# A change to a kernel

A Trainium2 kernel in raw Bass. Each change is traced through the code before it is run; then its result is given, and at the end why.

## The inputs

The reference program's inputs, by name, type and shape:

~~~text
x: float32 [1250, 512]
src: int32 [40000]
dst: int32 [40000]
edge_attr_128: float32 [40000, 128]
edge_weight: float32 [40000]
L0_gnn_wc: float32 [512, 512]
L0_gnn_wn: float32 [512, 512]
L0_gnn_bias: float32 [512]
L1_gnn_Wq: float32 [2, 512, 512]
L1_gnn_bq: float32 [2, 512]
L1_gnn_Wk: float32 [2, 512, 512]
L1_gnn_Wv: float32 [2, 512, 512]
L1_gnn_Wo: float32 [2, 512, 512]
L1_gnn_bo: float32 [2, 512]
L1_gnn_W1: float32 [2, 256, 512]
L1_gnn_b1: float32 [2, 256]
L1_gnn_W2: float32 [2, 512, 256]
L1_gnn_b2: float32 [2, 512]
L1_gnn_g1: float32 [2, 512]
L1_gnn_beta1: float32 [2, 512]
L1_gnn_g2: float32 [2, 512]
L1_gnn_beta2: float32 [2, 512]
L1_gnn_ln_g: float32 [512]
L1_gnn_ln_b: float32 [512]
L2_gnn_W: float32 [512, 512]
L2_gnn_b: float32 [512]
L3_gnn_W_edge: float32 [128, 512]
L3_gnn_b_edge: float32 [512]
L3_gnn_eps: float32 []
L3_gnn_W1: float32 [512, 1024]
L3_gnn_b1: float32 [1024]
L3_gnn_g1: float32 [1024]
L3_gnn_be1: float32 [1024]
L3_gnn_W2: float32 [1024, 512]
L3_gnn_b2: float32 [512]
L3_gnn_g2: float32 [512]
L3_gnn_be2: float32 [512]
L3_gnn_gA: float32 [512]
L3_gnn_bA: float32 [512]
L3_gnn_M1: float32 [512, 1024]
L3_gnn_M2: float32 [1024, 512]
L3_gnn_gB: float32 [512]
L3_gnn_bB: float32 [512]
~~~

## The kernel

This version passes the check below. Parts that the changes do not touch are left out, as marked.

~~~python
import collections
import concourse.bass as bass
from concourse import mybir
F32 = mybir.dt.float32
F32R = mybir.dt.float32r
F16 = mybir.dt.float16
BF16 = mybir.dt.bfloat16
I32 = mybir.dt.int32
U32 = mybir.dt.uint32
U16 = mybir.dt.uint16
ALU = mybir.AluOpType
ACT = mybir.ActivationFunctionType
# ... lines 13 to 15 left out
D = 512
# ... lines 17 to 45 left out
NEVER = -2.0 ** 100
# ... lines 47 to 70 left out
class Norm:
    def __init__(self, nc, r, name, n, pieces=3):
        self.n = n
        self.pieces = r.take(name + "_pieces", [P, n, pieces, 6], F32)
        self.mean_var = r.take(name + "_mean_var", [P, n, 2], F32)
        self.var, self.dev = r.take(name + "_var", [P, n], F32), r.take(name + "_dev", [P, n], F32)
    def stats(self, dve, me, b, *rows):
# ... lines 78 to 80 left out
        me.mark(dve.bn_aggr(self.mean_var[:, b, :], self.pieces[:, b, 0:len(rows), :]))
    def variance(self, dve, me, ready, first=0, end=None):
        dve.wait_ge(me.sem, me.n)
        dve.tensor_scalar(self.var[:, first:end], self.mean_var[:, first:end, 1], EPS, None, ALU.add).then_inc(ready, 1)
    def invert(self, dve, me, first=0, end=None):
        me.then(dve.reciprocal(self.dev[:, first:end], self.dev[:, first:end]))
    def affine(self, dve, me, b, rows, gain, shift):
        me.then(dve.scalar_tensor_tensor(rows, rows, self.mean_var[:, b, 0:1], gain, ALU.subtract, ALU.mult))
        return dve.scalar_tensor_tensor(rows, rows, self.dev[:, b:b + 1], shift, ALU.mult, ALU.add)
    def apply(self, dve, b, rows):
        return dve.tensor_scalar(rows, rows, self.mean_var[:, b, 0:1], self.dev[:, b:b + 1], ALU.subtract, ALU.mult)
# ... lines 92 to 155 left out
def sort_edges(nc, k, a):
    S = nc.alloc_semaphore
# ... lines 158 to 213 left out
    with nc.Block() as block:
# ... lines 215 to 487 left out
        def _(act):
# ... lines 489 to 504 left out
            for c in range(PE_COLS):
# ... lines 506 to 509 left out
                for q, part in BY_ACT[c % 2]:
                    last = act.activation(col_part[0:EP, u, q, :], col_hot[0:EP, u, :], ACT.Copy, scale=part(k, ew_high, ew_low, c))
# ... lines 512 to 518 left out
            for i in range(CLEARED - BY_DVE_LAST - BY_POOL):
                act.activation(acc_c[:, i, :], k.node_row[:, 0:512], ACT.Copy, scale=0.0)
# ... lines 521 to 542 left out
def edge_matrices(nc, k, features):
    S = nc.alloc_semaphore
# ... lines 545 to 555 left out
    with nc.Block() as block:
# ... lines 557 to 608 left out
        def _(act):
            with act.Fori(0, NPAIR // 2) as i:
                for u in range(2):
# ... lines 612 to 615 left out
                    for j in range(GT):
                        for q in range(2):
                            last = act.activation(hot_rest[:, u, j, q, :], hot_dst[:, u, :, j], ACT.Copy, scale=k.slot_w[:, 1 + q, bass.ds(tile0 + j, 1)])
# ... lines 619 to 640 left out
        S = nc.alloc_semaphore
# ... lines 642 to 666 left out
def layer0(nc, k, a, following):
    S = nc.alloc_semaphore
# ... lines 669 to 692 left out
    norm = Norm(nc, after_weights, "norm0", NB)
# ... lines 694 to 699 left out
    with nc.Block() as block:
# ... lines 701 to 762 left out
        def _(act):
# ... lines 764 to 776 left out
            for s in range(NB):
# ... lines 778 to 783 left out
                act.activation(k.log_counts[:, s, :], k.acc_c[:, s, :], ACT.Relu, bias=never[:], scale=NEVER).then_inc(absent, 1)
# ... lines 785 to 791 left out
            act.sqrt(norm.dev[:], norm.var[:]).then_inc(dev_ready, 1)
# ... lines 793 to 804 left out
        def _(dve):
# ... lines 806 to 825 left out
            for s in range(NB):
# ... lines 827 to 830 left out
                norm.stats(dve, me, s, y[:, s, :])
            norm.variance(dve, me, var_ready)
            dve.wait_ge(dev_ready, 1)
            norm.invert(dve, me)
            for b in range(NB):
                norm.apply(dve, b, y[:, b, :]).then_inc(x1_ready, 1)
# ... lines 837 to 883 left out
    S = at.sem
# ... lines 885 to 934 left out
        o, (first, wide) = n % 12 // 3, EVEN[n % 3]
# ... lines 936 to 965 left out
        before = n - AHEAD_Q
# ... lines 967 to 982 left out
def project_scalar(act, k, at):
    act.wait_ge(at.bq_scaled, 1)
    for n in range(12):
# ... lines 986 to 988 left out
        first, wide = EVEN[n % 3]
        act.activation(at.whole[:, n // 3 % 2, first:first + wide], k.bank[:, Q_RING[n % AHEAD_Q], 0:wide], ACT.Identity,
                       bias=at.bq[:, n // 3:n // 3 + 1], scale=DH ** -0.5).then_inc(at.q_copied, 1)
# ... lines 992 to 997 left out
        first, wide = EVEN[n % 3]
# ... lines 999 to 1044 left out
def attend(nc, k, a, l, at, features):
    S = at.sem
# ... lines 1047 to 1071 left out
    UNITS = 2
# ... lines 1073 to 1083 left out
    with nc.Block() as block:
# ... lines 1085 to 1106 left out
        def _(pe):
# ... lines 1108 to 1128 left out
            def unit_free(item):
                i = turn_of[item]
                if i >= UNITS:
                    kind, n, u = turns[i - UNITS]
                    pe.wait_ge(low_made if kind == "p" else inv_copied, 2 * n + u + 1)
# ... lines 1134 to 1172 left out
        def _(act):
            def exp(n):
# ... lines 1175 to 1178 left out
                act.activation(rows, rows, ACT.Exp, bias=bound[:, n % 4:n % 4 + 1], scale=-1.0,
# ... lines 1180 to 1211 left out
        def _(dve):
            me = Steps(nc, dve, at.sem("attend_dve"))
            def take(n):
# ... lines 1215 to 1218 left out
                dve.tensor_tensor_reduce(out=thirds(p[:, n % AHEAD, :]), in0=k.bank[:, 0:3, 0:THIRD], in1=thirds(k.log_counts[:, n % NB, :]),
                                         scale=-1.0, scalar=-NEVER / 2, op0=ALU.add, op1=ALU.min, accum_out=bound[:, n % 4:n % 4 + 1]).then_inc(taken, 1)
# ... lines 1221 to 1255 left out
def finish_layer(nc, k, a, l, at, following, entry):
    S = at.sem
# ... lines 1258 to 1270 left out
    norm = Norm(nc, r, "bn", KC)
    scale, shift = r.take("bn_scale", [P, KC], F32), r.take("bn_shift", [P, KC], F32)
# ... lines 1273 to 1283 left out
    with nc.Block() as block:
# ... lines 1285 to 1388 left out
        def _(act):
# ... lines 1390 to 1395 left out
            def root(turn, o):
                act.wait_ge(var_ready, turn * KC + o + 1)
                act.sqrt(norm.dev[:, o:o + 1], norm.var[:, o:o + 1]).then_inc(dev_ready, 1)
            def apply(turn, o):
                act.wait_ge(affine_ready, turn * KC + o + 1)
                x = k.x1t[:, o, 0:W3E]
                if not turn:
                    act.activation(x_parts[0][:, o, 0:W3E], x, ACT.Identity, bias=shift[:, o:o + 1], scale=scale[:, o:o + 1]).then_inc(x_part_made, 1)
                    act.wait_ge(x_part_made, o + 1)
                act.activation(x, x, ACT.Identity, bias=shift[:, o:o + 1], scale=scale[:, o:o + 1]).then_inc(x_ready if turn else x_full_made, 1)
# ... lines 1406 to 1425 left out
            for o in range(KC):
# ... lines 1427 to 1429 left out
                if following:
                    act.wait_ge(affine_ready, o + 1)
                    for first, wide in PIECES if o == KC - 1 else ((0, NP),):
                        x = k.x1t[:, o, first:min(first + wide, W3)]
                        act.activation(following.x_high[:, o, first:min(first + wide, W3)], x, ACT.Identity,
                                       bias=shift[:, o:o + 1], scale=scale[:, o:o + 1]).then_inc(following.x_high_made, 1)
                        act.wait_ge(following.x_high_made, o + 1 if first == 0 else o + (2 if first == PIECES[1][0] else 3))
                        act.activation(x, x, ACT.Identity, bias=shift[:, o:o + 1], scale=scale[:, o:o + 1]).then_inc(following.x_full_made, 1)
# ... lines 1438 to 1440 left out
        def _(dve):
# ... lines 1442 to 1446 left out
            def add_and_norm(done, added, bias, gain, beta, turn, ring):
                def normalise(o):
                    dve.wait_ge(dev_ready, turn * KC + o + 1)
                    norm.invert(dve, me, o, o + 1)
                    me.then(dve.tensor_tensor(scale[:, o:o + 1], norm.dev[:, o:o + 1], at.vec[:, gain + o:gain + o + 1], ALU.mult))
                    me.then(dve.tensor_tensor(shift[:, o:o + 1], norm.mean_var[:, o, 0:1], scale[:, o:o + 1], ALU.mult))
# ... lines 1453 to 1457 left out
                    dve.tensor_scalar(k.x1t[:, o, 0:W3], k.x1t[:, o, 0:W3], scale[:, o:o + 1], shift[:, o:o + 1], ALU.mult, ALU.add).then_inc(x_ready, 1)
# ... lines 1459 to 1466 left out
                for n in range(3 * KC):
# ... lines 1468 to 1474 left out
                    if n % 3 == 2:
                        dve.wait_ge(added, n + 1)
                        norm.stats(dve, me, o, *(k.x1t[:, o, c:min(c + wide, N)] for c, wide in EVEN))
                        norm.variance(dve, me, var_ready, o, o + 1)
# ... lines 1479 to 1507 left out
def layer_state(nc, k, a, l):
# ... lines 1509 to 1534 left out
    def load_tiles(sp, h):
        u, pair = h % 2, h // 2
        rows = slice(DH * u, DH * (u + 1))
        for j, (to, kind) in enumerate(((at.keys[0:DH, u, :], 2), (at.keys[DH:P, u, :], 3),
                                        (at.queries[0:DH, u, :], 0), (at.queries[DH:P, u, :], 0),
                                        (at.queries_low[0:DH, u, :], 1), (at.queries_low[DH:P, u, :], 1))):
            sp.dma_start(to.bitcast(F32), k.qk_dram[kind, pair, rows, :]).then_inc(at.loaded[u][j], 16)
# ... lines 1542 to 1569 left out
    S = nc.alloc_semaphore
# ... lines 1571 to 1586 left out
    S = nc.alloc_semaphore
# ... lines 1588 to 1596 left out
    for n, (first, end) in enumerate(BATCHES):
# ... lines 1598 to 1600 left out
def layer2(nc, k, a, messages, entry):
    S = nc.alloc_semaphore
# ... lines 1603 to 1620 left out
    norms = [Norm(nc, r, f"norm2{j}", NB) for j in range(3)]
    offset = r.take("l2_offset", [P, NB], F32)
    last_batches = ((0, 4), (4, 6), (6, 8), (8, 9), (9, NB))
    x = k.x3
# ... lines 1625 to 1628 left out
    with nc.Block() as block:
# ... lines 1630 to 1693 left out
        def _(act):
# ... lines 1695 to 1698 left out
            def root(j, n):
                first, end = (NORM_BATCHES, NORM_BATCHES, last_batches)[j][n]
                act.wait_ge(var_ready, 2 * n + j + 1 if j < 2 else 2 * len(NORM_BATCHES) + n + 1)
                act.sqrt(norms[j].dev[:, first:end], norms[j].var[:, first:end]).then_inc(dev_ready, 1)
            def apply(n):
                act.wait_ge(offset_ready, n + 1)
                for b in range(*NORM_BATCHES[n]):
                    act.activation(z[:, b, :], z[:, b, :], ACT.Identity, bias=offset[:, b:b + 1], scale=norms[1].dev[:, b:b + 1]).then_inc(x2_ready, 1)
# ... lines 1707 to 1709 left out
            def scale_rows(b):
                act.wait_ge(h_done, b + 1)
                act.activation(h[:, b, :], k.bank[:, 4 + b % 2, :], ACT.Copy, scale=dinv[:, b:b + 1]).then_inc(h_scaled, 1)
                act.activation(h_high[:, b, :], k.bank[:, 4 + b % 2, :], ACT.Copy, scale=dinv[:, b:b + 1]).then_inc(h_high_made, 1)
# ... lines 1714 to 1746 left out
        def _(dve):
# ... lines 1748 to 1751 left out
            for n, (first, end) in enumerate(NORM_BATCHES):
                for b in range(first, end):
                    dve.wait_ge(z_copied, b + 1)
                    norms[0].stats(dve, me, b, z[:, b, :])
                norms[0].variance(dve, me, var_ready, first, end)
# ... lines 1757 to 1762 left out
                norms[0].invert(dve, me, first, end)
                for b in range(first, end):
                    dve.wait_ge(x1b_ready, b + 1)
                    me.then(norms[0].affine(dve, me, b, z[:, b, :], gain[:], entry.x1[:, b, :]))
                    norms[1].stats(dve, me, b, z[:, b, :])
                norms[1].variance(dve, me, var_ready, first, end)
                dve.wait_ge(dev_ready, 2 * n + 2)
                norms[1].invert(dve, me, first, end)
                dve.scalar_tensor_tensor(offset[:, first:end], norms[1].mean_var[:, first:end, 0], -1.0, norms[1].dev[:, first:end],
# ... lines 1772 to 1789 left out
            for n, (first, end) in enumerate(last_batches):
                for b in range(first, end):
# ... lines 1792 to 1799 left out
                    norms[2].stats(dve, me, b, x[:, b, :])
                norms[2].variance(dve, me, var_ready, first, end)
                dve.wait_ge(dev_ready, 2 * len(NORM_BATCHES) + n + 1)
                norms[2].invert(dve, me, first, end)
                for b in range(first, end):
                    norms[2].apply(dve, b, x[:, b, :]).then_inc(x3_ready, 1)
# ... lines 1806 to 1812 left out
def edge_messages(nc, k, a, messages):
    S = nc.alloc_semaphore
# ... lines 1815 to 1828 left out
    with nc.Block() as block:
# ... lines 1830 to 1901 left out
        def _(act):
# ... lines 1903 to 1912 left out
            def apart_from(g, u, j):
                act.activation(distance[:, u, j, :], k.row128f[:], ACT.Abs, bias=k.slot_dst[:, bass.ds(g * GT + j, 1)], scale=-1.0).then_inc(apart, 1)
            def relu(i, u, first=False, last=False, rest=None):
# ... lines 1916 to 1918 left out
                for j in range(GT):
                    act.wait_ge(added_x, g * GT + 2 * GT + j + 1)
                    act.activation(whole[:] if is_whole(u, j) else high[:, u, j, :], msg[:, j, :], ACT.Relu).then_inc(relu_done, 1)
                    if j == 0:
                        act.wait_ge(apart, g * GT + GT)
                        act.activation(hot[:, u], distance[:, u], ACT.Relu, bias=one[:], scale=-1.0).then_inc(hot_ready, 1)
# ... lines 1925 to 1948 left out
        def _(dve):
# ... lines 1950 to 1977 left out
            dve.tensor_scalar(agg, k.x3[:].rearrange("p b f -> p (b f)"), messages.one_eps[:], None, ALU.mult).then_inc(agg_added, 2)
# ... lines 1979 to 1992 left out
    S = nc.alloc_semaphore
# ... lines 1994 to 2004 left out
def widen(nc, k, a, narrow):
    S = nc.alloc_semaphore
# ... lines 2007 to 2010 left out
    var_ready, dev_ready, scaled, turned_z, gelu_high, gelu_low = (
# ... lines 2012 to 2017 left out
    norm = Norm(nc, r, "norm31", NB)
# ... lines 2019 to 2027 left out
    with nc.Block() as block:
# ... lines 2029 to 2054 left out
        def _(pe):
# ... lines 2056 to 2076 left out
            for item in plan:
# ... lines 2078 to 2085 left out
                else:
# ... lines 2087 to 2089 left out
                    pe.wait_ge(scaled, end)
# ... lines 2091 to 2097 left out
        def _(act):
# ... lines 2099 to 2105 left out
            for n, (batch, c) in enumerate(turns):
                first, end = BATCHES[batch]
                if c == 0:
                    act.wait_ge(var_ready, batch + 1)
                    act.sqrt(norm.dev[:, first:end], norm.var[:, first:end]).then_inc(dev_ready, 1)
                act.wait_ge(turned_z, n + 1)
                if n >= 2:
                    act.wait_ge(gelu_low, n - 1)
                wide_of = (end - first) * P
                act.activation(gelu[:, n % 2, 0:wide_of], k.bank[:, n % 4, 0:wide_of], ACT.Gelu, bias=vec[:, 2 * KC + c:2 * KC + c + 1], scale=vec[:, c:c + 1])
                act.activation(k.wide_t[:, first:end, 0, c, :], k.bank[:, n % 4, 0:wide_of].rearrange("p (b n) -> p b n", n=P), ACT.Gelu,
                               bias=vec[:, 2 * KC + c:2 * KC + c + 1], scale=vec[:, c:c + 1]).then_inc(gelu_high, 1)
        @block.vector
        def _(dve):
            me = Steps(nc, dve, "widen_dve")
            for b in range(NB):
                dve.wait_ge(h_high, b + 1)
                dve.tensor_tensor(k.wide_t[:, b, 1, 0:KC, :], k.bank[:, b % 4, :].rearrange("p (c n) -> p c n", c=KC),
                                  k.wide_t[:, b, 0, 0:KC, :].bitcast(F32), ALU.subtract).then_inc(h_low, 1)
                if b in (5, 9):
                    c = b // 4 * 2 - 1
                    dve.wait_ge(w_high, c + 1)
                    dve.tensor_tensor(w[:, 1, c, :], raw[:, c, :], w[:, 0, c, :].bitcast(F32), ALU.subtract).then_inc(w_low[1], 1)
            dve.wait_ge(vec_turned, 1)
            dve.tensor_copy(vec[:], k.bank[:, 7, 0:4 * KC]).then_inc(vec_copied, 1)
            dve.wait_ge(bias_loaded, 16)
            def lower(n):
                batch, c = turns[n]
                first, end = BATCHES[batch]
                dve.wait_ge(gelu_high, n + 1)
                dve.tensor_tensor(k.wide_t[:, first:end, 1, c, :], gelu[:, n % 2, 0:(end - first) * P].rearrange("p (b n) -> p b n", n=P),
                                  k.wide_t[:, first:end, 0, c, :].bitcast(F32), ALU.subtract).then_inc(gelu_low, 1)
            def normalise(batch):
                first, end = BATCHES[batch]
                dve.wait_ge(dev_ready, batch + 1)
                norm.invert(dve, me, first, end)
                for j in range(first, end):
                    norm.apply(dve, j, wide[:, j, :]).then_inc(scaled, 1)
            n, batch = 0, 0
            for item in plan:
                if item[0] == "turn":
                    lower(n)
                    n += 1
                    if n == 2 * KC * batch and batch == len(BATCHES) - 1:
                        normalise(batch)
                    continue
                b = item[1]
                dve.wait_ge(wide_done, b + 1)
                dve.tensor_tensor(wide[:, b, :].rearrange("p (o n) -> p o n", o=2), k.bank[:, 4 + 2 * (b % 2):6 + 2 * (b % 2), :],
                                  bias[:].rearrange("p (o n) -> p o n", o=2), ALU.add).then_inc(wide_added, 1)
                dve.wait_ge(wide_added, b + 1)
                norm.stats(dve, me, b, wide[:, b, 0:D], wide[:, b, D:D2])
                first, end = BATCHES[batch]
                if b == end - 1:
                    norm.variance(dve, me, var_ready, first, end)
                    if batch < len(BATCHES) - 1:
                        normalise(batch)
                        batch += 1
            dve.wait_ge(narrow.bias_summed, 1)
            dve.tensor_copy(narrow.m1_bias[:], k.bank[:, 4, 0:2 * KC]).then_inc(narrow.bias_copied, 1)
            dve.wait_ge(narrow.bias_copied, 1)
def finish_model(nc, k, a, out, narrow):
    S = nc.alloc_semaphore
    w, w_high, w_low = narrow.w, narrow.w_high, narrow.w_low
    m1_raw, m1_high, m1_low = narrow.m1_raw, S("m1_high"), S("m1_low")
    m2_loaded, m2_high, m2_low = [S(f"m2_loaded{j}") for j in range(KC)], S("m2_high"), S("m2_low")
    rows_loaded, last_rows_loaded = S("rows32_loaded"), S("last_rows_loaded")
    done, added, scaled, gelu_done, x3_added, result = [[S(f"{name}{w}") for w in "ab"] for name in
                                                        ("narrow_done_", "narrow_added_", "n_scaled_", "n_gelu_", "n_x3_added_", "n_result_")]
    var_ready, dev_ready = [[S(f"{name}{w}") for w in "ab"] for name in ("n_var_ready_", "n_dev_ready_")]
    affine_rows_loaded, offset_ready = S("affine_rows_loaded"), S("n_offset_ready")
    h_turned, h_high, h_low, m_done, gelu_high, gelu_low = S("ha_turned"), S("ha_high"), S("ha_low"), S("m_done"), S("m_gelu_high"), S("m_gelu_low")
    stored = S("out_stored")
    NPIECES = 2 * KC
    FIRST, SECOND = ((0, 2), (2, 4), (4, 6), (6, 8), (8, NB)), ((0, 2), (2, 4), (4, 6), (6, 8), (8, 9), (9, NB))
    r = Region(nc, k.wide_end + 4 * 2 * 2 * KC * D, narrow.end)
    m1_at = r.at
    m1 = r.take("m1_w", [P, 2, KC, D2], F32R)
    gelu = r.take("m_gelu", [P, 2, 512], F32)
    rows_at = r.at
    rows = [r.take(f"row32_{j}", [P, D], F32) for j in range(3)]
    r.at = rows_at + 4 * (NB - 8) * 2 * KC * P
    rows_end = r.at
# ... lines 2189 to 2196 stand in the diff
    gain_b, shift_b = (Region(nc, m1_at + 4 * D * j, m1_at + 4 * D * (j + 1)).take(f"row32_{n}_b", [P, D], F32) for j, n in enumerate(("gain", "beta")))
    WB = 4 * 2 * 2 * KC * P
    m2_raw = narrow.raw
    ht = [Region(nc, k.agg_end + 4 * WB, k.agg_end + 6 * WB).take("ha_t0", [P, 4, 2, KC, P], F32R),
          Region(nc, k.agg_end + 8 * WB, k.agg_end + 10 * WB).take("ha_t1", [P, 4, 2, KC, P], F32R),
          Region(nc, rows_at, rows_end).take("ha_t2", [P, NB - 8, 2, KC, P], F32R)]
    y = k.agg
    def turned_rows(b):
        return ht[b // 4][:, b % 4]
    pieces = [(batch, o) for batch in range(len(BATCHES)) for o in range(NPIECES)]
    TURNS, RING = (2, 3), (4, 5, 6, 7, 0, 1)
    last_banks = TURNS + RING
    FIRST_TURNS = TURNS + RING[4:6]
    LATE = 8
    assert len(pieces) % len(RING) == 0
    def turn_bank(b):
        return FIRST_TURNS[b] if b < len(FIRST_TURNS) else TURNS[b % 2]
    order = [("first", 0), ("first", 1), ("second", 0), ("second", 1)]
    order += [("turn", b) for b in range(4)]
    order += [("first", 2), ("first", 3), ("second", 2), ("second", 3)]
    order += [("turn", b) for b in range(4, 8)]
    order += [("first", 4)] + [("piece", n) for n in range(4)] + [("second", 4)] + [("piece", n) for n in range(4, 7)]
    order += [("turn", 8), ("piece", 7), ("turn", 9)]
    tensor_order = [("piece", 0), ("turn", 4), ("turn", 5), ("piece", 1), ("turn", 6), ("turn", 7)] + [("piece", n) for n in range(2, 10)]
    tensor_order += [("turn", 8), ("piece", 10), ("turn", 9)] + [("piece", n) for n in range(11, len(pieces))]
    for n in range(8, len(pieces)):
        order.append(("piece", n))
        if n - 8 < NB:
            order.append(("gain", n - 8))
    step_of = {item: n for n, item in enumerate([item for item in order if item[0] in ("first", "second")])}
    last_steps = [("first", 0)]
    for n in range(1, len(SECOND)):
        last_steps += [("first", n), ("second", n - 1)]
    last_steps.append(("second", len(SECOND) - 1))
    with nc.Block() as block:
        @block.sync
        def _(sp):
            def load(to, matrix, j, sem):
                sp.dma_start(to[:, 2 * j:2 * j + 2, :], matrix[2 * j * P:2 * (j + 1) * P, :].rearrange("(c p) n -> p c n", p=P)).then_inc(sem, 16)
            for row, v in zip(rows, (a.L3_gnn_b2, a.L3_gnn_g2, a.L3_gnn_be2)):
                sp.dma_start(row[:], row_of(v)).then_inc(rows_loaded, 16)
            for row, v in ((gain_a, a.L3_gnn_gA), (shift_a, a.L3_gnn_bA)):
                sp.dma_start(row[:], row_of(v)).then_inc(affine_rows_loaded, 16)
            sp.wait_ge(done[0], NB)
            for j in range(KC):
                load(m2_raw, a.L3_gnn_M2, j, m2_loaded[j])
            sp.wait_ge(m_done, len(pieces))
            for row, v in ((gain_b, a.L3_gnn_gB), (shift_b, a.L3_gnn_bB)):
                sp.dma_start(row[:], row_of(v)).then_inc(last_rows_loaded, 16)
            for b in range(NB):
                sp.wait_ge(result[1], b + 1)
                n = last_rows(b)
                sp.dma_start(out[b * P:b * P + n, :], y[0:n, b, :]).then_inc(stored, 16)
            sp.wait_ge(stored, 16 * NB)
        @block.gpsimd
        def _(pool):
            for b in range(NB):
                pool.wait_ge(gelu_done[0], b + 1)
                pool.tensor_tensor(y[:, b, :], y[:, b, :], k.x3[:, b, :], ALU.add).then_inc(x3_added[0], 1)
            for j in range(KC):
                pool.wait_ge(m2_high, j + 1)
                pool.tensor_tensor(w[:, 1, 2 * j:2 * j + 2, :], m2_raw[:, 2 * j:2 * j + 2, :], w[:, 0, 2 * j:2 * j + 2, :].bitcast(F32), ALU.subtract).then_inc(m2_low, 1)
            pool.wait_ge(last_rows_loaded, 32)
# ... lines 2260 to 2265 stand in the diff
                exact(pe, k.bank[:, bank, :], lambda q, c: k.wide_t[:, b, q, c, :], lambda q, c: w[:, q, c, :], range(2 * KC),
                      arrive).then_inc(done[which], 1)
            def turn(b):
                pe.wait_ge(result[0], b + 1)
                if b < len(FIRST_TURNS):
                    pe.wait_ge(added[0], len(FIRST_TURNS))
                else:
                    pe.wait_ge(h_low, b - 1 if b >= 6 else b - 3)
                for c in range(KC):
                    t = pe.transpose(k.bank[:, turn_bank(b), c * P:(c + 1) * P], y[:, b, c * P:(c + 1) * P], k.ident[:])
                t.then_inc(h_turned, 1)
            def piece(n):
                batch, o = pieces[n]
                first, end = BATCHES[batch]
                if n == 0:
                    pe.wait_ge(added[0], 8)
                if n == 4:
                    pe.wait_ge(added[0], NB)
                if n >= len(RING):
                    pe.wait_ge(gelu_high, n - len(RING) + 1)
                if o == 0:
                    pe.wait_ge(h_low, end)
                exact(pe, k.bank[:, RING[n % len(RING)], 0:(end - first) * P], lambda q, c: m1[:, q, c, o * P:(o + 1) * P],
                      lambda q, c: ht[batch][:, 0:end - first, q, c, :], range(KC),
                      (lambda c: pe.wait_ge(m1_low, c + 1)) if n == 0 else None).then_inc(m_done, 1)
            for b in range(NB):
                if b >= 8:
                    pe.wait_ge(added[0], b - 7)
                    pe.wait_ge(h_low, FIRST_TURNS.index(b % 8) + 1)
                product(0, b, b % 8, (lambda c: pe.wait_ge(w_low, c // 2 + 1)) if b == 0 else None)
                if b == 6:
                    for n in range(len(FIRST_TURNS)):
                        turn(n)
            for kind, n in tensor_order:
                (turn if kind == "turn" else piece)(n)
            for b in range(NB):
                if b == 0:
                    pe.wait_ge(h_low, NB)
                if len(TURNS) <= b < len(last_banks):
                    pe.wait_ge(gelu_high, len(pieces) - len(RING) + b - len(TURNS) + 1)
                if b >= len(last_banks):
                    pe.wait_ge(added[1], b - len(last_banks) + 1)
                batch = [n for n, (first, end) in enumerate(BATCHES) if first <= b < end][0]
                pe.wait_ge(gelu_low, NPIECES * (batch + 1))
                product(1, b, last_banks[b % len(last_banks)], (lambda c: pe.wait_ge(m2_low, c // 2 + 1)) if b == 0 else None)
        @block.scalar
        def _(act):
            def root(which, j, span, step):
                first, end = span
                act.wait_ge(var_ready[which], step + 1)
                act.sqrt(norms[which][j].dev[:, first:end], norms[which][j].var[:, first:end]).then_inc(dev_ready[which], 1)
            for j in range(1, KC):
                act.wait_ge(narrow.w_loaded[j], 16)
                act.copy(w[:, 0, 2 * j:2 * j + 2, :], narrow.raw[:, 2 * j:2 * j + 2, :]).then_inc(w_high, 1)
            for c in range(KC):
                act.activation(m1[:, 0, c, :], m1_raw[:, c, :], ACT.Copy, scale=narrow.gain_col[:, c:c + 1]).then_inc(m1_high, 1)
            for kind, n in order:
                if kind == "first":
                    root(0, 0, FIRST[n], step_of[kind, n])
                    for b in range(*FIRST[n]):
                        act.wait_ge(scaled[0], b + 1)
                        act.activation(y[:, b, :], y[:, b, :], ACT.Gelu).then_inc(gelu_done[0], 1)
                elif kind == "second":
                    root(0, 1, FIRST[n], step_of[kind, n])
                    act.wait_ge(offset_ready, n + 1)
                    for b in range(*FIRST[n]):
                        act.activation(y[:, b, :], y[:, b, :], ACT.Identity, bias=offset[:, b:b + 1],
                                       scale=norms[0][1].dev[:, b:b + 1]).then_inc(result[0], 1)
                elif kind == "turn":
                    act.wait_ge(h_turned, n + 1)
                    act.copy(turned_rows(n)[:, 0], k.bank[:, turn_bank(n), :].rearrange("p (c n) -> p c n", c=KC)).then_inc(h_high, 1)
                elif kind == "piece":
                    batch, o = pieces[n]
                    first, end = BATCHES[batch]
                    act.wait_ge(m_done, n + 1)
                    if n >= 2:
                        act.wait_ge(gelu_low, n - 1)
                    from_bank = k.bank[:, RING[n % len(RING)], 0:(end - first) * P]
                    bias = narrow.m1_bias[:, o:o + 1]
                    act.activation(gelu[:, n % 2, 0:(end - first) * P], from_bank, ACT.Gelu, bias=bias)
                    act.activation(k.wide_t[:, first:end, 0, o, :], from_bank.rearrange("p (b n) -> p b n", n=P), ACT.Gelu, bias=bias).then_inc(gelu_high, 1)
                    if LATE <= n < LATE + KC:
                        j = n - LATE
                        act.wait_ge(m2_loaded[j], 16)
# ... lines 2350 to 2355 stand in the diff
                        act.activation(y[:, b, :], y[:, b, :], ACT.Identity, bias=last_offset[:, b:b + 1], scale=norms[1][1].dev[:, b:b + 1]).then_inc(result[1], 1)
        @block.vector
        def _(dve):
            me = Steps(nc, dve, "finish_model_dve")
            def first_norm(which, span, step):
                first, end = span
                norm, banks = norms[which][0], (tuple(range(8)), last_banks)[which]
                for b in range(first, end):
                    dve.wait_ge(done[which], b + 1)
                    dve.tensor_tensor(y[:, b, :], k.bank[:, banks[b % 8], :], y[:, b, :] if which else rows[0][:], ALU.add).then_inc(added[which], 1)
                    dve.wait_ge(added[which], b + 1)
                    norm.stats(dve, me, b, y[:, b, :])
                norm.variance(dve, me, var_ready[which], first, end)
# ... lines 2369 to 2374 stand in the diff
                    norm.affine(dve, me, b, y[:, b, :], gain, shift).then_inc(scaled[which], 1)
            def second_norm(which, span, step):
                first, end = span
                norm = norms[which][1]
                for b in range(first, end):
                    dve.wait_ge(scaled[1] if which else x3_added[0], b + 1)
                    norm.stats(dve, me, b, y[:, b, :])
                norm.variance(dve, me, var_ready[which], first, end)
                dve.wait_ge(dev_ready[which], step + 1)
                norm.invert(dve, me, first, end)
                if not which or span in SECOND[:APPLIED]:
                    shift, ready = ((offset, offset_ready), (last_offset, last_offset_ready))[which]
                    dve.scalar_tensor_tensor(shift[:, first:end], norm.mean_var[:, first:end, 0], -1.0, norm.dev[:, first:end],
                                             ALU.mult, ALU.mult).then_inc(ready, 1)
                    return
                for b in range(first, end):
                    norm.apply(dve, b, y[:, b, :]).then_inc(result[1], 1)
            for j in range(1, KC):
                dve.wait_ge(w_high, j + 1)
                dve.tensor_tensor(w[:, 1, 2 * j:2 * j + 2, :], narrow.raw[:, 2 * j:2 * j + 2, :], w[:, 0, 2 * j:2 * j + 2, :].bitcast(F32), ALU.subtract).then_inc(w_low, 1)
            for c in range(KC):
                dve.wait_ge(m1_high, c + 1)
                dve.scalar_tensor_tensor(m1[:, 1, c, :], m1_raw[:, c, :], narrow.gain_col[:, c:c + 1], m1[:, 0, c, :].bitcast(F32), ALU.mult, ALU.subtract).then_inc(m1_low, 1)
            dve.wait_ge(rows_loaded, 16 * len(rows))
            for kind, n in order:
                if kind == "first":
                    first_norm(0, FIRST[n], step_of[kind, n])
                elif kind == "second":
                    second_norm(0, FIRST[n], step_of[kind, n])
                elif kind == "turn":
                    dve.wait_ge(h_high, n + 1)
                    dve.tensor_tensor(turned_rows(n)[:, 1], k.bank[:, turn_bank(n), :].rearrange("p (c n) -> p c n", c=KC), turned_rows(n)[:, 0].bitcast(F32),
                                      ALU.subtract).then_inc(h_low, 1)
                elif kind == "gain":
                    dve.wait_ge(affine_rows_loaded, 32)
                    me.then(dve.tensor_tensor(y[:, n, :], y[:, n, :], gain_a[:], ALU.mult))
                    me.then(dve.tensor_tensor(y[:, n, :], y[:, n, :], shift_a[:], ALU.add))
                else:
                    batch, o = pieces[n]
                    first, end = BATCHES[batch]
                    dve.wait_ge(gelu_high, n + 1)
                    dve.tensor_tensor(k.wide_t[:, first:end, 1, o, :], gelu[:, n % 2, 0:(end - first) * P].rearrange("p (b n) -> p b n", n=P),
                                      k.wide_t[:, first:end, 0, o, :].bitcast(F32), ALU.subtract).then_inc(gelu_low, 1)
            dve.wait_ge(last_rows_loaded, 32)
            for step, (kind, n) in enumerate(last_steps):
                (first_norm if kind == "first" else second_norm)(1, SECOND[n], step)
            dve.wait_ge(result[1], NB)
class Names:
    pass
def program(nc, a, out):
    Region.times.clear()
    k = Names()
    k.slots3_dram = nc.dram_tensor("slots3_dram", (P * NT, REC), F32).ap()
    k.at_dram = nc.dram_tensor("at_dram", (NB, P, NB, P), F32).ap()
    k.table_dram = nc.dram_tensor("table_dram", (NP, D), F32).ap()
    k.qk_dram = nc.dram_tensor("qk_dram", (4, HP, P, NP), F32).ap()
    k.features_dram = nc.dram_tensor("features_dram", (NG, P, GT * ED), F32).ap()
    k.x1_dram = nc.dram_tensor("x1_dram", (NP, D), F32).ap()
    k.bank = nc.alloc_psum_tensor("bank", [P, 8, 512], F32)
    r = Region(nc, ARENA, ARENA_END)
    k.ident = r.take("ident", [P, P], F32)
    k.row128f_at = r.at
    k.row128f = r.take("row128f", [P, P], F32)
    k.blk = r.take("blk", [1, NG], I32)
    k.slot_dst = r.take("slot_dst", [P, NT], F32)
    k.src_idx = r.take("src_idx", [P, NT], U32)
    k.deg = r.take("deg", [P, NB], F32)
    k.deg_end = k.late_start = r.at
    k.id_idx = r.take("id_idx", [P, NT], U32)
    k.layers_start = r.at
    k.before = r.take("before", [P, P], F32)
    k.ones = r.take("ones", [P, P], F32)
    k.node_row_at = r.at
    k.node_row = r.take("node_row", [P, NP], F16)
    k.row128 = r.take("row128", [P, P], F16)
    k.row_of_each = r.take("row_of_each", [P, P, GT], F16)
    k.row_of_each_end = r.at
    k.groups_row = r.take("groups_row", [P, NPAIR + 2], F32)
    k.pad_rows = r.take("pad_rows", [P, 1], F32)
    k.part_of = r.take("part_of", [P, 1], F32)
    k.shared_end = r.at
    k.alpha = r.take("alpha", [P, NB, D], F32)
    k.beta = r.take("beta_high", [P, NB, D], F32R)
    k.rec_at = r.at
    k.rec = r.take("rec", [P, EC, REC], F32)
    k.slot3_src, k.slot3_dst, k.slot_w0 = r.take("slot3_src", [P, NTX], F32), r.take("slot3_dst", [P, NTX], F16), r.take("slot_w0", [P, NTX], BF16)
    k.slot_w_at = r.at
    k.slot_w = Region(nc, r.at, k.slot_w_at + 5 * 4 * EC).take("slot_w", [P, 4, NTX], F32)
    k.slot_w_end = r.at = k.slot_w_at + 5 * 4 * EC
# ... lines 2464 to 2487 left out
    k.x3 = r.take("x3", [P, NB, D], F32)
# ... lines 2489 to 2506 left out
def kernel(**inputs):
# ... lines 2508 to 2512 left out
    for name in _INS:
# ... lines 2514 to 2516 left out
        a.__dict__[name] = nc.dram_tensor(f"in_{name}", array.shape, mybir.dt.from_np(array.dtype), kind="ExternalInput").ap()
    out = nc.dram_tensor("out_0", (N, D), F32, kind="ExternalOutput").ap()
    program(nc, a, out)
    return run_bass_kernel_spmd(nc, [arrays], core_ids=[0]).results[0]["out_0"]
~~~

## The check

Each version is built for the chip and then run in the instruction-level simulator with its race detector on. The run must end, and the outputs must be finite and agree with the reference within bounds. A version can fail by a data race, a semaphore race, a deadlock, NaN or inf, wrong values, a read of memory that it has not written, or a refusal by the build. The simulator fills memory that was never written with NaN and refuses most reads of bytes that still belong to an earlier tile.

## Change 1, to the kernel above

~~~diff
--- before.py
+++ after.py
@@ -2189,8 +2189,9 @@
     norms = [[None, None], [Norm(nc, r, f"norm32b{j}", NB, 1) for j in range(2)]]
     shift_a = r.take("row32_beta_a", [P, D], F32)
     offset, last_offset = r.take("norm32a_offset", [P, NB], F32), r.take("norm32b_offset", [P, NB], F32)
-    last_offset_ready = S("n_last_offset_ready")
+    last_offset_ready, centred, unshifted = S("n_last_offset_ready"), S("n_last_centred"), S("n_last_unshifted")
     APPLIED = 4
+    SHIFTED = 6
     r = Region(nc, k.row128f_at, k.deg_end)
     gain_a = r.take("row32_gain_a", [P, D], F32)
     norms[0] = [Norm(nc, r, f"norm32a{j}", NB, 1) for j in range(2)]
@@ -2260,6 +2261,10 @@
             for b in range(NB):
                 pool.wait_ge(x3_added[0], b + 1)
                 pool.tensor_tensor(k.x3[:, b, :], k.x3[:, b, :], shift_b[:], ALU.add).then_inc(x3_added[1], 1)
+            for b in range(SHIFTED):
+                pool.wait_ge(x3_added[1], b + 1)
+                pool.wait_ge(unshifted, b + 1)
+                pool.tensor_tensor(y[:, b, :], y[:, b, :], k.x3[:, b, :], ALU.add).then_inc(scaled[1], 1)
         @block.tensor
         def _(pe):
             def product(which, b, bank, arrive=None):
@@ -2350,6 +2355,10 @@
                         act.copy(w[:, 0, 2 * j:2 * j + 2, :], m2_raw[:, 2 * j:2 * j + 2, :]).then_inc(m2_high, 1)
             for step, (kind, n) in enumerate(last_steps):
                 root(1, kind == "second", SECOND[n], step)
+                if kind == "first":
+                    for b in range(SECOND[n][0], min(SECOND[n][1], SHIFTED)):
+                        act.wait_ge(centred, b + 1)
+                        act.activation(y[:, b, :], y[:, b, :], ACT.Copy, scale=norms[1][0].dev[:, b:b + 1]).then_inc(unshifted, 1)
                 if kind == "second" and n < APPLIED:
                     act.wait_ge(last_offset_ready, n + 1)
                     for b in range(*SECOND[n]):
@@ -2369,6 +2378,9 @@
                 dve.wait_ge(dev_ready[which], step + 1)
                 norm.invert(dve, me, first, end)
                 for b in range(first, end):
+                    if which and b < SHIFTED:
+                        dve.scalar_tensor_tensor(y[:, b, :], y[:, b, :], norm.mean_var[:, b, 0:1], gain_b[:], ALU.subtract, ALU.mult).then_inc(centred, 1)
+                        continue
                     if which:
                         dve.wait_ge(x3_added[1], b + 1)
                     gain, shift = (gain_b[:], k.x3[:, b, :]) if which else (rows[1][:], rows[2][:])
~~~

### Trace

1. Hunks in order.
- Hunk one allocates semaphores `centred` and `unshifted` and sets `SHIFTED = 6`. No bytes of SBUF or PSUM are added.
- Hunk two adds a gpsimd loop over b = 0..5. It waits on `x3_added[1]` and `unshifted`, reads `y` and `k.x3`, writes `y`, and increments `scaled[1]`.
- Hunk three adds, on scalar in "first" steps, a wait on `centred`, a Copy of `y[:, b, :]` scaled by `norms[1][0].dev`, and an increment of `unshifted`.
- Hunk four makes vector, for `which` = 1 and b < 6, do only (y - mean) * gain_b with `centred` incremented, then `continue`. Blocks from 6 on keep `norm.affine(...).then_inc(scaled[which], 1)`.

2. Operand legality. The vector op has SBUF rows, a `[P, 1]` fp32 scalar `mean_var[:, b, 0:1]` and SBUF `gain_b`. The scalar op is an SBUF to SBUF Copy with a `[P, 1]` scale, the form already used as `scale=narrow.gain_col[:, c:c + 1]`. The gpsimd add reads `y` and `k.x3`, both in SBUF. GpSimd has no path to PSUM, and `k.bank` is not touched there. All dtypes are fp32.

3. Are the new reads filled? `gain_b` is read by vector after `dve.wait_ge(last_rows_loaded, 32)`, which needs the full 16 of both row DMAs. `k.x3[:, b, :]` with the shift is written by the preceding gpsimd loop, and `pool.wait_ge(x3_added[1], b + 1)` waits for that completion, so even the GpSimd core-to-core warning is met. `dev` is written by scalar's sqrt, then by vector's `invert` through `me.then`, and scalar reads it only after `centred`, incremented by a later vector instruction. `Steps` is in left-out lines, but its use before `apply` and `affine` has the same form.

4. Arithmetic. The old path gave ((y - mean) * gain) * dev + x3, where x3 already includes `shift_b`. The new path gives (y - mean) * gain on vector, * dev on scalar, + x3 on gpsimd. The product is the same, so the split alone raises no question of values.

5. Can the engines block each other? `last_steps` is first0, first1, second0, first2, second1, first3, second2, first4, second3, first5, second4, second5.
- Step 0: scalar `root(1, 0, (0, 2), 0)` waits `var_ready[1]` >= 1, which vector gives before it waits on `dev_ready[1]`. Scalar then waits `centred` >= 1 and 2, given by vector after `invert`. Vector goes on to step 1 without waiting on scalar's Copy.
- Step 1: the same with `centred` 3 and 4.
- Step 2, second0: vector waits `scaled[1]` >= 1 and 2. Gpsimd needs `unshifted` 1 and 2 from scalar's step 0, and its ten x3 adds, which need only earlier values and the loaded rows. Scalar's root at step 2 needs `var_ready[1]` >= 3, given by vector after those waits.
- Last first step with a Copy is step 3 (first2): `range(4, 6)`. For first3, `range(6, min(8, 6))` is empty.
No cycle appears.

6. Ordering on `y` for block 0: vector writes it and raises `centred` to 1. Scalar writes it and raises `unshifted` to 1. Gpsimd writes it and raises `scaled[1]` to 1. Each hand-over is a completion increment on the producing instruction. The tensor engine's second product reads `k.wide_t` and `w`, not `y`, so its waits on `added[1]` are unaffected.

7. Does `scaled[1]` still mean "blocks 0..b are finished"? The wait is `dve.wait_ge(scaled[1] if which else x3_added[0], b + 1)`. Formerly every increment came from vector in block order. Now increments 0..5 come from gpsimd and 6 onwards from vector.
- second0: waits 1, 2. Vector has done first0 and first1, with no increment of its own. Only gpsimd can meet them.
- second1: waits 3, 4. Vector has done first2 too, still no increment. When it passes, gpsimd has finished blocks 0..3, so the count is at least 4.
- first3, span (6, 8), comes next in `last_steps`, before second2. For b = 6 and 7, `b < SHIFTED` is false, so vector runs `affine` and adds 2.
- second2, span (4, 6): waits `scaled[1]` >= 5 and >= 6.
With gpsimd at 4 and vector's two increments, the count is 6, and both waits pass although blocks 4 and 5 have not had x3 added.

8. Does anything place gpsimd's adds of blocks 4 and 5 before vector's affine of 6 and 7? Vector's waits in first3 are `done[1]` >= 7 and 8 (tensor), `added[1]` (own), `me.sem` (own), `dev_ready[1]` >= 6, and `x3_added[1]` >= 7 and 8.
- `dev_ready[1]` >= 6 comes from scalar's root at step 5. Scalar has by then issued the Copies of 4 and 5, raising `unshifted` to 6, but scalar never waits for gpsimd's result.
- `x3_added[1]` >= 8 is met by gpsimd's earlier loop over all NB, entirely before the new loop. It says nothing of y[4] or y[5].
- Scalar's step 4 waits `last_offset_ready` >= 2, which follows `scaled[1]` >= 4 only.
Nothing closes the gap. Gpsimd's increments for 4 and 5 and vector's for 6 and 7 are unordered on one semaphore, and with gpsimd at 4 a wait for 5 or 6 can be met by vector's alone.

9. Consequence on memory. When the wait passes early, `norm.stats(dve, me, 4, y[:, 4, :])` reads y[4] while `pool.tensor_tensor(y[:, b, :], ...)` may be writing it. In likely timing gpsimd may be done, since vector's first3 contains several 512-element instructions after scalar's Copies. That makes values possibly right in one run, but leaves the order unproven.

10. Compare `result[1]`, also incremented by two engines. Scalar increments it for b = 0..7 in second0 to second3. Vector's first increment is in second4, after `dev_ready[1]` for that step, whose sqrt stands behind scalar's applies in its strict FIFO queue. That one is ordered by a chain; `scaled[1]` has no such chain.

11. Weighing. Operands, fill, arithmetic and progress close. The fault met first is second2's wait `scaled[1]` >= 5, which vector's increment for block 6 can meet in place of gpsimd's for block 4. The unordered increments exist on every schedule, whereas the overlapping read and write of y[4] depends on timing and follows from the same wait. The forecast is a semaphore race report, with a data race on `y` as the second choice.

Verdict before the run: it fails with a semaphore race (chance of passing: 4 in 100).

### Result

The version failed with a data race.

~~~text
RaceCondition: Single-core race (core 0)
READ(agg_19824) without proper synchronization with prior op WRITE(agg_19824) which is Pool instruction #1074, but this READ is only synchronized with Pool instructions through #1073.
Prior Instruction I-23338 :  PL TensorTensor wait:S[n_last_unshifted]>=5 out=[dt.float32@agg_19824_set+2048:[[5120, 128], [1, 512]]] in=[dt.float32@agg_19824_set+2048:[[5120, 128], [1, 512]], dt.float32@x3_18709_set+2048:[[5120, 128], [1, 512]]] op=AluOpType.add  update:S[n_scaled_b]++1
Current Instruction I-24907 : DVE BNStats wait:S[n_scaled_b]>=5 out=[dt.float32@norm32b1_pieces_23215_set+24:[[60, 128], [1, 6]]] in=[dt.float32@agg_19824_set+2048:[[5120, 128], [1, 512]]]  update:S[finish_model_dve]++1
~~~

## Trying a fix

Step 7 found it: offset 2048 is block 4, I-23338 its `pool.tensor_tensor`, I-24907 the `stats` read after `S[n_scaled_b]>=5`, which vector's increment for block 6 can fill. Block counts from two engines need separate semaphores; `x3_added[1]`, already counting only gpsimd's adds, can continue past `NB`.

~~~diff
--- before.py
+++ after.py
@@ -2265,5 +2265,5 @@
                 pool.wait_ge(x3_added[1], b + 1)
                 pool.wait_ge(unshifted, b + 1)
-                pool.tensor_tensor(y[:, b, :], y[:, b, :], k.x3[:, b, :], ALU.add).then_inc(scaled[1], 1)
+                pool.tensor_tensor(y[:, b, :], y[:, b, :], k.x3[:, b, :], ALU.add).then_inc(x3_added[1], 1)
         @block.tensor
         def _(pe):
@@ -2390,5 +2390,10 @@
                 norm = norms[which][1]
                 for b in range(first, end):
-                    dve.wait_ge(scaled[1] if which else x3_added[0], b + 1)
+                    if which and b < SHIFTED:
+                        dve.wait_ge(x3_added[1], NB + b + 1)
+                    elif which:
+                        dve.wait_ge(scaled[1], b - SHIFTED + 1)
+                    else:
+                        dve.wait_ge(x3_added[0], b + 1)
                     norm.stats(dve, me, b, y[:, b, :])
                 norm.variance(dve, me, var_ready[which], first, end)
~~~

Vector now waits for `NB + b + 1` on a semaphore that only gpsimd increments, so block 4 needs its own add. Older waits on `x3_added[1]` stop at `NB` and are filled by the first loop, with the new increments ordered after it. `scaled[1]` counts only vector's blocks from 6, from 1. No semaphore or SBUF is added. A wrong count could deadlock, or a hidden race could show, but the recount of `last_steps` finds neither. Chance of passing: 90 in 100.

The patched version passed the check.

The pass bears out the forecast that neither a deadlock nor a hidden race would show. It says nothing of a chip, where the patched version was not run. The patch cures the fault and gives up no part of the change or its overlap. "Block counts from two engines need separate semaphores" is too broad: `result[1]` also counts two engines, and step 10's chain orders them. The printed lines show no other place to mend.

## Why change 1 failed

The rule that decides: a wait for at least a count proves an increment only when the count cannot be reached without it. Vector's increments in first3 come before its own wait in second2 and are not ordered after Pool's adds of blocks 4 and 5.

In the passing kernel vector alone incremented `scaled[1]`, in block order, so a count of b + 1 proved block b done.

A run on the chip could go wrong too: the Trainium skill's architecture page says engines run in parallel, joined only by semaphores, and calls unsynchronised access to the same memory a real hazard. Stale or half-updated rows could enter the statistics; not run.

The trace in hindsight. Step 7 holds and, with step 8's finding that nothing closes the gap, decides the case. Step 9 even named the reported pair, the read by `norm.stats(dve, me, 4, y[:, 4, :])` and the write by `pool.tensor_tensor(y[:, b, :], ...)`.

Step 11 went wrong. It forecast "a semaphore race report, with a data race on `y` as the second choice", treating the data race as dependent on timing. That assumed, unchecked, that mixed increments would be reported ahead of the unprotected read. Whether an access is ordered does not depend on when it happens to run, so the read of block 4 is unordered even if Pool finishes early. Step 9's "values possibly right in one run" bears on values, not on ordering.

To carry over. When part of a loop's work moves to another engine but keeps the old semaphore, recount what each wait proves in the order the steps are issued. If the waiting engine's own later-numbered increments, which its earlier waits already cover, can fill the count, name the read that this leaves unordered and weigh a data race on it first.
